# A change to a kernel

A Trainium2 kernel in raw Bass. Each change is traced through the code before it is run; then its result is given, and at the end why.

## The inputs

From the reference program:

~~~python
kernel_name = 'mk_adaln_d1_jaxref_r2_f5b9ad'
~~~

The reference program's inputs, by name, type and shape:

~~~text
L0_attn_x: float32 [2, 4096, 512]
L0_attn_win_f: float32 [2048, 512]
L0_attn_wconv_f: float32 [1024, 1, 4]
L0_attn_bconv_f: float32 [1024]
L0_attn_wx_f: float32 [64, 1024]
L0_attn_wdt_f: float32 [1024, 32]
L0_attn_bdt_f: float32 [1024]
L0_attn_Alog_f: float32 [1024, 16]
L0_attn_Dp_f: float32 [1024]
L0_attn_wout_f: float32 [512, 1024]
L0_attn_win_b: float32 [2048, 512]
L0_attn_wconv_b: float32 [1024, 1, 4]
L0_attn_bconv_b: float32 [1024]
L0_attn_wx_b: float32 [64, 1024]
L0_attn_wdt_b: float32 [1024, 32]
L0_attn_bdt_b: float32 [1024]
L0_attn_Alog_b: float32 [1024, 16]
L0_attn_Dp_b: float32 [1024]
L0_attn_wout_b: float32 [512, 1024]
L0_attn_wproj: float32 [512, 1024]
L0_attn_bproj: float32 [512]
L0_ffn_weight: float32 [512, 512]
L0_ffn_bias: float32 [512]
L0_c: float32 [2, 512]
L0_wmod: float32 [512, 3072]
~~~

## The kernel

This version passes the check below. Parts that the changes do not touch are left out, as marked.

~~~python
import concourse.bass as bass
from concourse import mybir
from contextlib import ExitStack
ACT = mybir.ActivationFunctionType
ALU = mybir.AluOpType
AX = mybir.AxisListType
EXP_LN = "natural_log_exp_and_others"
SILU = "silu_and_others"
f32 = mybir.dt.float32
u32 = mybir.dt.uint32
f8 = mybir.dt.float8e4
P = 128
D = 512
DI = 1024
N = 16
# ... lines 16 to 20 left out
T = 512
TT = T // P
KD = D // P
MT = DI // P
NQ = N // 2
POS = MT * NQ
CH_DIR = ROWS // T
CHUNKS = 2 * CH_DIR
# ... lines 29 to 36 left out
TURNED = (1, 5, 9)
ASIDE = (3, 4, 7, 11)
LATE = 3
SIDE = tuple(sorted(TURNED + ASIDE))
STRAIGHT = [n for n in range(N) if n not in SIDE]
NS, NA, NT = len(STRAIGHT), len(ASIDE), len(TURNED)
PLACES = 4
JOINS = {n: min(n // 2 + LATE, NQ - 1) for n in ASIDE}
HC, HR = 4, NA
KEPT_BEHIND = 4
AHEAD = 6
GROUP = 32
NG = P // GROUP
assert MT * NS % HC == 0 and SIDE[-1] + KEPT_BEHIND < N
GENERAL = [
    ("D1", (0,), 0), ("Z0", (1, 2), 1), ("O0", (2, 2, 3, 3, 4, 4, 5, 5), 0), ("O1", (6, 6, 7, 7, 9, 9, 10, 10), 0),
    ("D2", (7,), 1), ("Z1", (9, 10), 1), ("O2", (11, 11, 12, 12, 13, 13, 14, 14), 0), ("D3", (15,), 1),
    ("O3", (15, 15, 17, 17, 18, 18, 19, 19), 0), ("Z2", (17, 18), 1), ("U0", (20, 20), 1), ("U1", (21, 21), 0),
    ("D4", (23,), 1), ("C0", (24,), 0), ("Z3", (25, 26), 1), ("U2", (26, 26), 0), ("C1", (28,), 0),
# ... lines 56 to 58 left out
    ("X", (50, 51, 53, 54), 0), ("K", (56,), 1), ("D0", (56,), 0), ("Z7", (58, 59), 0), ("H0", (58,), 1),
# ... lines 60 to 62 left out
PER_TILE = [(f"Y{(j - 1) % MT}", (j * NQ,), OWN_BANK) for j in range(MT)]
PER_TILE += [(f"T{j * N + n}", (j * NQ + n // 2 + 1,), OWN_BANK) for j in range(MT) for n in TURNED]
# ... lines 65 to 71 left out
URGENT = [f"Z{j}" for j in range(MT)] + ["U3"]
SOON = [f"T{j * N + TURNED[-1]}" for j in range(MT)]
TAKE = {name: at[-1] + (2 if name[0] in "ZTUCDXK" and name not in SOON else 1) for name, at, bank in SCHEDULE}
assert all(TAKE[name] <= POS - 1 for name in TAKE)
BY_ACT = [name for name in sorted(AT, key=lambda name: (TAKE[name], name not in URGENT, NUM[name])) if name[0] != "Y"]
EVA = len(BY_ACT)
NUM_ACT = {name: e for e, name in enumerate(BY_ACT)}
GATED = {7: (("Z", 0),), 15: (("Z", 1),), 23: (("Z", 2),), 31: (("C", 0), ("Z", 3)), 39: (("C", 2), ("Z", 4)),
         47: (("C", 4), ("Z", 5)), 53: (("C", 6), ("Z", 6)), 63: (("Z", 7),)}
assert all(TAKE[f"{kind}{m + (kind == 'C')}"] < p + (kind == "Z") and (kind == "C" or p // NQ == m) for p in GATED for kind, m in GATED[p])
assert sorted(m for p in GATED for kind, m in GATED[p] if kind == "C") == list(range(0, MT, 2))
assert sorted(m for p in GATED for kind, m in GATED[p] if kind == "Z") == list(range(MT))
PROLOGUE = ([f"H{k}" for k in range(KD)] + [f"U{m}" for m in range(MT)] + ["X", "D0", "K"] + [f"H{k}'" for k in range(KD)] + ["G"])
PRO = len(PROLOGUE)
PRO_NUM = {name: e for e, name in enumerate(PROLOGUE)}
def made_in(i, name):
    if i == 0:
        return name[0] != "O" and name != f"Y{MT - 1}"
    if i == CHUNKS - 1:
        return name[0] not in "UCXKH" and name != "D0"
    return i < CHUNKS - 2 or name[0] != "H"
# ... lines 93 to 99 stand in the diff
def batch_of_chunk(c):
    return (0, 1, 1, 0)[c // CH_SEQ] if c < CHUNKS else 0
def scan_stage(nc, io, dram):
    with ExitStack() as ctx:
        sb = lambda name, shape, dt=f32: ctx.enter_context(nc.sbuf_tensor(name, shape, dt))
        ps = lambda name, shape: ctx.enter_context(nc.psum_tensor(name, shape, f32))
        sem = lambda name: ctx.enter_context(nc.semaphore(name))
        ident = sb("ident", [P, P])
        win_u, wtap = sb("win_u", [P, RING, KD, P]), sb("wtap", [P, RING, NG, GROUP])
        win_z, skip = sb("win_z", [P, 2, KD, P]), sb("skip", [P, 2, P])
        wx, wdt, comb = sb("wx", [P, MT, RANK + 2 * N]), sb("wdt", [RANK, DI]), sb("comb", [P, MT, D])
        bconv, bdt, A = sb("bconv", [P, MT]), sb("bdt", [P, MT]), sb("A", [P, 2, MT * N])
        mods, gains, no_bias = sb("mods", [P, NB, 2, KD]), sb("gains", [P, NB, 2, KD]), sb("no_bias", [P, 1])
        taps, gtaps, stack = sb("taps", [P, MT, TAPS]), sb("gtaps", [P, 2, MT * NG]), sb("stack", [P, GROUP])
        cT, bproj, skips = sb("cT", [P, KD, NB]), sb("bproj", [P, KD]), sb("skips", [P, 2, MT])
        sign, size = sb("sign", [P, KD, NB]), sb("size", [P, KD, NB])
        eps, row_stats, mv = sb("eps", [P, 1]), sb("row_stats", [P, TT, 6]), sb("mv", [P, TT, 2])
        rstd, nb = sb("rstd", [P, TT]), sb("nb", [P, TT])
        xin, tapped = comb[:, 0:TT, :], comb[:, TT:2 * TT, :]
        pre, hist = sb("pre", [P, 2, T]), sb("hist", [P, MT, HALO])
        outev = pre
# ... lines 121 to 124 left out
        Bb, Cb = sb("Bb", [P, N, T]), sb("Cb", [P, N, T])
        sp_a, sp_r = sb("sp_a", [P, T]), sb("sp_r", [P, T])
        delta, du = sb("delta", [P, 2, T]), sb("du", [P, 2, T])
        dBu = sb("dBu", [P, AHEAD, 2, T])
        hC, hR, turned = sb("hC", [P, HC, T]), sb("hR", [P, HR, T]), sb("turned", [P, NT, T])
        CT = sb("CT", [P, 2, TT, N])
        yt = sb("yt", [P, T])
        state = sb("state", [P, MT * N])
        wmod = dBu[:, 0:4].rearrange("p a b t -> p (a b t)").rearrange("p (k n) -> p k n", k=KD)
        wgain = hR
        wout = u[:, 1].rearrange("p m t -> p (m t)").rearrange("p (k n) -> p k n", k=KD)
        wproj = xin
        halves = lambda ap: ap.rearrange("p m n -> p (m n)").rearrange("p (k n) -> p k n", k=KD)
        wout_late, wproj_late = halves(comb[:, TT:TT + 2, :]), halves(comb[:, TT + 2:TT + 4, :])
        skip_diag = Cb[:, 0:4].rearrange("p n t -> p (n t)").rearrange("p (d m c) -> p d m c", d=2, m=MT)
        wtaps = Cb[:, 4:8].rearrange("p n t -> p (n t)").rearrange("p (d m c) -> p d m c", d=2, m=MT * NG)
        scans = ps("scans", [P, PLACES, T])
        dA = [scans[:, k, :] for k in range(PLACES)]
        yT = ps("yT", [P, T])
        bg = [ps("bg0", [P, T]), ps("bg1", [P, T]), ps("bg2", [P, T])]
        consts_made, cleared = sem("consts_made"), sem("cleared")
        x_loaded, wx_loaded, wdt_loaded = sem("x_loaded"), sem("wx_loaded"), sem("wdt_loaded")
        comb_loaded = [sem("comb_loaded0"), sem("comb_loaded1")]
        bconv_loaded, A_loaded, c_loaded, small_loaded = (sem("bconv_loaded"), sem("A_loaded"), sem("c_loaded"),
                                                          sem("small_loaded"))
        wmod_loaded, wgain_loaded = [sem(f"wmod_loaded{k}") for k in range(KD)], sem("wgain_loaded")
        wout_loaded, wout_late_loaded, wproj_late_loaded = (sem("wout_loaded"), sem("wout_late_loaded"),
                                                            sem("wproj_late_loaded"))
        silu_made, mod_mm, mods_made, gain_step = sem("silu_made"), sem("mod_mm"), sem("mods_made"), sem("gain_step")
        A_made, stack_made, wtaps_made, wtaps_stored = (sem("A_made"), sem("stack_made"), sem("wtaps_made"),
                                                        sem("wtaps_stored"))
# ... lines 156 to 161 stand in the diff
                                                  sem("tapped_loaded"))
        wz_loaded, sk_loaded = ([sem(f"wz_loaded{k}") for k in range(2)], [sem(f"sk_loaded{k}") for k in range(2)])
        B_loaded, C_loaded = ([sem(f"B_loaded{q}") for q in range(NQ)], [sem(f"C_loaded{q}") for q in range(NQ)])
        dbc_stored, out_stored = sem("dbc_stored"), [sem("out_stored0"), sem("out_stored1")]
        ln_done = sem("ln_done")
        bg_ready, bg_free = sem("bg_ready"), sem("bg_free")
        hist_made = sem("hist_made")
        u_made, z_made = sem("u_made"), sem("z_made")
        dl_exp, dl_ln, delta_made, du_made = sem("dl_exp"), sem("dl_ln"), sem("delta_made"), sem("du_made")
        dA_made, dBu_made, h_made = sem("dA_made"), sem("dBu_made"), sem("h_made")
        hR_made, hR_used, side_saved = sem("hR_made"), sem("hR_used"), sem("side_saved")
        hC_made, hC_used, state_saved = sem("hC_made"), sem("hC_used"), sem("state_saved")
        yT_taken, gated = sem("yT_taken"), sem("gated")
# ... lines 175 to 181 stand in the diff
        TAKEN_TO = [PRO + sum(len(names) for names in TAKEN[:i]) for i in range(CHUNKS + 1)]
        ALL_READY, ALL_FREED = MADE_TO[CHUNKS], TAKEN_TO[CHUNKS]
        def ready(i, name):
            return MADE_TO[i] + MADE[i].index(name) + 1 if i >= 0 and made_in(i, name) else MADE_TO[max(i, 0)]
        def freed(i, name):
            return TAKEN_TO[i] + TAKEN[i].index(name) + 1
        def user_of_bank_before(i, name):
            users = [other for other, _, bank in SCHEDULE if bank == BANK[name]]
            at = i * len(users) + users.index(name) - 1
# ... lines 191 to 202 stand in the diff
            def load_x(rows, row0, place=xin, there=x_loaded):
                for tt in range(TT):
                    sp.dma_start(place[:, tt, :], io[rows][row0 + tt * P:row0 + (tt + 1) * P, :]).then_inc(there, 16)
            def load_wu(d, m):
                sp.dma_start(win_u[:, m % RING].rearrange("p k c -> p (k c)"), io["win"][d, m]).then_inc(wu_loaded[m % RING], 16)
            def load_wt(d, m):
                sp.dma_start(wtap[:, m % RING].rearrange("p j c -> p (j c)"),
                             dram["wtap"][d, m]).then_inc(wt_loaded[m % RING], 16)
            def store_pre(par, m):
                sp.dma_start(dram["pre"][par, m][:, HALO:], pre[:, m % 2, :]).then_inc(pre_stored[m % 2], 16)
            def load_tapped(par, m):
                rows = dram["pre"][par, m].rearrange("(j c) w -> c j w", c=GROUP)
                for k in range(TAPS):
                    sp.dma_start(tapped[k * GROUP:(k + 1) * GROUP, :, :], rows[:, :, k:k + T]).then_inc(tapped_loaded, 16)
            def store_hist(par):
                sp.dma_start(dram["pre"][par].rearrange("m p w -> p m w")[:, :, 0:HALO], hist[:]).then_inc(hist_stored, 16)
            def load_comb(d, half):
                sp.dma_start(comb[:, half * TT:(half + 1) * TT, :],
                             dram["comb"][d][:, half * TT * D:(half + 1) * TT * D]).then_inc(comb_loaded[half], 16)
            def load_z(d, j):
                sp.dma_start(win_z[:, j % 2].rearrange("p k c -> p (k c)"), io["win"][d, MT + j]).then_inc(wz_loaded[j % 2], 16)
# ... lines 224 to 227 left out
            def load_late(w):
                pair, half = w % TT, w // TT
                sp.dma_start(wproj_late, io["wprojT"][D:2 * D, half * HALF_D:(half + 1) * HALF_D].rearrange(
                    "(k p) n -> p k n", p=P)).then_inc(wproj_late_loaded, 16)
                sp.dma_start(wout_late, io["wout"][1][:, pair * 2 * P:(pair + 1) * 2 * P].rearrange(
                    "(k p) n -> p k n", p=P)).then_inc(wout_late_loaded, 16)
            def load_BC(s, stored, last, turned, d):
                sp.dma_start(dram["bc"][s], dbc[RANK:RANK + 2 * N, :]).then_inc(dbc_stored, 16)
                sp.wait_ge(dbc_stored, stored)
                for q in range(NQ):
                    if last is not None:
                        sp.wait_ge(dBu_made, last * NQ + q + 1)
# ... lines 240 to 242 left out
                    if last is not None:
                        if 2 * q in ASIDE or 2 * q + 1 in ASIDE:
                            sp.wait_ge(hR_used, aside(last, 2 * q + 2) + R0)
                        else:
                            sp.wait_ge(hC_made, straight(last, 2 * q + 2))
                    src = dram["bc"][s][N + 2 * q:N + 2 * q + 2, :].rearrange("n t -> (n t)")
                    sp.dma_start(Cb[:, 2 * q:2 * q + 2, :].rearrange("p n t -> p (n t)"),
                                 src.partition_broadcast(P)).then_inc(C_loaded[q], 16)
                    if q == NQ - 3 and last is not None and turned is not None:
                        sp.wait_ge(bg_ready, turned)
                        load_comb(d, 0)
            def chunk(i, s, rows, row0, d, d1, d2):
                for p in range(POS):
                    j, g = p // NQ, i * MT + p // NQ
# ... lines 257 to 273 left out
                    if 1 <= i <= MT and p == COMB_LATE + 3:
                        pair, half = (i - 1) % TT, (i - 1) // TT
                        sp.wait_ge(comb_taken, MT + i)
                        sp.dma_start(dram["comb"][1].rearrange("p (m n) -> p m n", n=D)[:, 2 * pair:2 * pair + 2, half * HALF_D:(half + 1) * HALF_D],
# ... lines 278 to 282 left out
                    if p % NQ == 1 and j > 0:
# ... lines 284 to 370 left out
            for q in range(NQ):
                sp.wait_ge(B_loaded[q], 16 * CHUNKS)
                sp.wait_ge(C_loaded[q], 16 * CHUNKS)
            for k in range(RING):
                sp.wait_ge(wu_loaded[k], 16 * len(range(k, MT, RING)) * CHUNKS)
                sp.wait_ge(wt_loaded[k], 16 * len(range(k, MT, RING)) * (CHUNKS - 1))
            for k in range(2):
                sp.wait_ge(wz_loaded[k], 64 * CHUNKS)
                sp.wait_ge(sk_loaded[k], 64 * CHUNKS)
                sp.wait_ge(comb_loaded[k], 16 * (CHUNKS - 2 + k))
                sp.wait_ge(comb_stored[k], 8 * MT + (1 - k) * 16 * MT)
                sp.wait_ge(pre_stored[k], 64 * (CHUNKS - 1))
            sp.wait_ge(hist_stored, 16 * (CHUNKS - 1))
            sp.wait_ge(tapped_loaded, 16 * TAPS * MT * (CHUNKS - 1))
            sp.wait_ge(wdt_loaded, 32 * CHUNKS)
            sp.wait_ge(taps_loaded, 16)
            sp.wait_ge(bconv_loaded, 16 * (CHUNKS - 1))
            sp.wait_ge(wx_loaded, 16 * (CHUNKS - 1))
        @block.gpsimd
        def _(pool):
            pool.memset(ident[:], 0.0).then_inc(consts_made, 1)
            pool.wait_ge(consts_made, 1)
            pool.affine_select(out=ident[:], in_=ident[:], compare_op=ALU.not_equal, fill=1.0, base=0,
# ... lines 394 to 400 stand in the diff
            for k in range(TAPS):
                pool.wait_ge(stack_made, k + 1)
                pool.affine_select(out=stack[:], in_=stack[:], compare_op=ALU.not_equal, fill=1.0, base=-k * GROUP,
                                   pattern=[[-1, GROUP]], channel_multiplier=1).then_inc(stack_made, 1)
            pool.wait_ge(stack_made, TAPS + 1)
            pool.wait_ge(small_loaded, 48)
            for d in range(2):
                pool.tensor_tensor(wtaps[:, d], stack[:].unsqueeze(1).broadcast_to([P, MT * NG, GROUP]),
                                   gtaps[:, d].unsqueeze(2).broadcast_to([P, MT * NG, GROUP]),
                                   ALU.mult).then_inc(wtaps_made, 1)
            pool.memset(dbc[:], 0.0).then_inc(consts_made, 1)
            def steps(g, m, s, made):
                pool.wait_ge(dl_ln, g + 1)
                pool.tensor_tensor(delta[:, m % 2, :], sp_a[:], sp_r[:], ALU.add).then_inc(delta_made, 1)
                pool.wait_ge(delta_made, g + 1)
                if m == 0:
                    pool.wait_ge(u_made, made)
                pool.tensor_tensor(du[:, m % 2, :], delta[:, m % 2, :], u[:, s, m, :], ALU.mult).then_inc(du_made, 1)
            steps(0, 0, 0, MT)
            for i in range(CHUNKS):
                s = i % 2
                for j in range(MT):
                    g = i * MT + j
                    pool.wait_ge(du_made, g + 1)
                    for q in range(NQ):
                        p = j * NQ + q
                        pool.wait_ge(h_made, g * N + 2 * (q + 1 - AHEAD) + H0)
                        before, pair = divmod(g * NQ + q - AHEAD, NQ)
                        for n in (2 * pair, 2 * pair + 1):
                            if before >= 0 and n in SIDE:
                                pool.wait_ge(side_saved, side(before, n) + 1)
                            if before >= 0 and n in ASIDE:
                                pool.wait_ge(hR_made, aside(before, n) + 1)
                            if before >= 0 and n in TURNED:
                                pool.wait_ge(bg_ready, ready(before // MT, f"T{before % MT * N + n}"))
                        if j == 0:
                            pool.wait_ge(B_loaded[q], i * 16 + 16)
                        pool.tensor_tensor(dBu[:, ring(g, q)], Bb[:, 2 * q:2 * q + 2, :],
                                           du[:, j % 2, :].unsqueeze(1).broadcast_to([P, 2, T]),
                                           ALU.mult).then_inc(dBu_made, 1)
                        for n in ASIDE:
                            if q == JOINS[n]:
                                k = ASIDE.index(n)
                                pool.wait_ge(h_made, g * N + n + 1 + H0)
                                pool.wait_ge(hR_used, aside(g, n) + 1)
# ... lines 446 to 449 left out
                                pool.tensor_tensor(hR[:, k, :], dBu[:, ring(g, n // 2), n % 2, :], Cb[:, n, :], ALU.mult).then_inc(hR_made, 1)
                        if q == 6 and g + 1 < CHUNKS * MT:
                            m, ms = (j + 1, s) if j + 1 < MT else (0, 1 - s)
                            pool.wait_ge(dA_made, g * N + DU0)
                            pool.wait_ge(dBu_made, g * NQ + 1)
                            steps(g + 1, m, ms, i * MT + 2 * MT)
        @block.scalar
        def _(act):
# ... lines 458 to 473 left out
            def take_u(made, bank, c, m, stored):
# ... lines 475 to 482 left out
                act.mul(hist[:, m, :], bank[:, T - HALO:T], 1.0 if (c + 1) % CH_SEQ else 0.0).then_inc(hist_made, 1)
                act.copy(pre[:, m % 2, :], bank[:]).then_inc(bg_free, 1)
# ... lines 485 to 487 left out
            def silu_u(taken, m, count, s):
                act.wait_ge(bg_free, taken)
                both = u[:, s, m:m + count, :].rearrange("p m t -> p (m t)")
                act.activation(both, both, ACT.Silu).then_inc(u_made, count)
            def take_z(made, bank, g):
                act.wait_ge(bg_ready, made)
                act.wait_ge(gated, g + 1)
                act.copy(z[:], bank[:]).then_inc(bg_free, 1)
# ... lines 496 to 498 left out
            def take_dbc(made, bank):
                act.wait_ge(bg_ready, made)
                act.copy(dbc[0:RANK + 2 * N, :], bank[0:RANK + 2 * N, :]).then_inc(bg_free, 1)
            def take_CT(made, bank, slot):
                act.wait_ge(bg_ready, made)
                rows = bank[:].rearrange("p (t n) -> p t n", t=TT)
                act.copy(CT[:, slot], rows[:, :, RANK + N:RANK + 2 * N]).then_inc(bg_free, 1)
            def take_turned(made, bank, n, s):
                act.wait_ge(bg_ready, made)
                for tt in range(TT):
                    ins = act.mul(turned[:, TURNED.index(n), tt * P:(tt + 1) * P], bank[:, tt * P:(tt + 1) * P],
# ... lines 510 to 516 left out
                    act.wait_ge(pre_stored[tt], min(c, CHUNKS - 1) * 64)
                if tt == 0 and 2 <= c <= MT + 1:
                    act.wait_ge(comb_stored[0], 8 * MT + (c - 1) * 16)
                b = batch_of_chunk(c - 1)
                act.activation(outev[:, tt % 2, :], bank[:], ACT.Identity, scale=gains[:, b, 0, tt:tt + 1],
                               bias=gains[:, b, 1, tt:tt + 1] if c <= CH_DIR else no_bias[:, 0:1]).then_inc(bg_free, 1)
            def take_comb(w, bank):
                act.wait_ge(comb_mm, w + 1)
                if w >= MT:
                    act.wait_ge(pre_stored[0], (w - MT + 2) * 64)
                elif w >= 2:
                    act.wait_ge(comb_stored[w % 2], w // 2 * 16)
                act.copy(outev[:, w % 2 if w < MT else 0, :], bank[:]).then_inc(comb_taken, 1)
            def take_yT(g, last_read):
                act.wait_ge(hC_used, straight(g + 1, 0))
                act.wait_ge(bg_ready, last_read)
                act.copy(yt[:], yT[:]).then_inc(yT_taken, 1)
            def deviation(c):
                act.wait_ge(rows_made, c + 1)
                if c > 0:
                    act.wait_ge(ln_done, c * TT)
# ... lines 538 to 543 stand in the diff
                act.activation(place[:, tt, :], place[:, tt, :], ACT.Identity, scale=rstd[:, tt:tt + 1],
                               bias=nb[:, tt:tt + 1]).then_inc(ln_done, 1)
            def step_dA(g, i, j, n):
# ... lines 547 to 562 stand in the diff
                    if k == 0:
                        act.wait_ge(wdt_loaded, i * 32 + 64)
                    take_step(made, bank, g + 1, k)
                if kind == "O":
                    if k == 0 and i == 1:
                        act.wait_ge(gain_step, 4)
                    take_out(made, bank, i, k)
                if kind == "U":
                    take_u(made, bank, i + 1, k, i * 16 + 16)
                if kind == "C":
                    if k == 0:
                        act.wait_ge(bconv_loaded, i * 16 + 16)
                    take_conv(made, bank, k, 1 - s)
                if kind == "X":
                    act.wait_ge(dbc_stored, i * 16 + 16)
                    take_dbc(made, bank)
                if kind == "T":
                    take_turned(made, bank, k % N, s)
                if kind == "K":
                    take_CT(made, bank, 1 - s)
                if kind == "H":
# ... lines 584 to 593 left out
            act.mul(A[:], A[:], -1.0).then_inc(A_made, 1)
            act.wait_ge(consts_made, 3)
            act.wait_ge(small_loaded, 48)
            for d in range(2):
                for m in range(MT):
                    ins = act.mul(skip_diag[:, d, m, :], ident[:], skips[:, d, m:m + 1])
# ... lines 600 to 623 left out
                if m == MT - 2:
                    act.dma_start(wgain[:], io["wmod"][:, 2 * D:3 * D].rearrange("(k p) n -> p k n", p=P)).then_inc(wgain_loaded, 16)
                if m == MT - 1:
                    act.dma_start(wproj, io["wprojT"][0:D].rearrange("(k p) n -> p k n", p=P)).then_inc(wout_loaded, 16)
                    act.dma_start(wout, io["wout"][0].rearrange("(k p) n -> p k n", p=P)).then_inc(wout_loaded, 16)
            nc.scalar.preload_act_table_set(EXP_LN)
            act.wait_ge(consts_made, 4)
            act.wait_ge(cleared, 1)
            take_dbc(PRO_NUM["X"] + 1, bg[PRO_NUM["X"] % 3])
            act.wait_ge(wdt_loaded, 32)
            take_step(PRO_NUM["D0"] + 1, bg[PRO_NUM["D0"] % 3], 0, 0)
            take_CT(PRO_NUM["K"] + 1, bg[PRO_NUM["K"] % 3], 0)
            step_exp(PRO_NUM["D0"] + 1)
            step_ln(0)
            act.wait_ge(A_made, 2)
            for i in range(CHUNKS):
                s = i % 2
                act.wait_ge(bg_free, freed(i - 1, "K") if i > 0 else PRO_NUM["K"] + 1)
                for j in range(MT):
                    g = i * MT + j
                    m, ms = (j + 1, s) if j + 1 < MT else (0, 1 - s)
# ... lines 645 to 652 stand in the diff
                            step_exp(freed(i, f"D{m}"))
# ... lines 654 to 660 stand in the diff
                            if p == TAKE[name] and made_in(i, name):
                                take(name, i, s, g)
                        if p in GATED:
                            nc.scalar.preload_act_table_set(SILU)
                            for kind, k in GATED[p]:
                                if kind == "C" and i + 1 < CHUNKS:
                                    silu_u(freed(i, f"C{k + 1}"), k, 2, 1 - s)
                                if kind == "Z":
                                    silu_z(freed(i, f"Z{k}"))
                            nc.scalar.preload_act_table_set(EXP_LN)
                        for name in BY_ACT:
                            if p == TAKE[name] and name not in URGENT and made_in(i, name):
                                take(name, i, s, g)
                        for w in range(MT):
                            if i == 0 and p == COMB_AT[w] + 1:
                                take_comb(w, bg[BANK["O0"]])
                        if 1 <= i <= MT and p == COMB_LATE + 3:
# ... lines 678 to 683 stand in the diff
            take_yT(MT * CHUNKS - 1, ready(CHUNKS - 1, "Y6"))
            for tt in range(TT):
                take_out(ALL_READY + tt + 2, bg[tt % 2], CHUNKS, tt)
        @block.tensor
        def _(pe):
            def bank_free(i, name):
                c, before = user_of_bank_before(i, name)
                if i == 0 and name == "U1":
                    pe.wait_ge(comb_taken, MT)
                elif 1 <= i <= MT and name == "K":
                    pe.wait_ge(comb_taken, MT + i)
                elif before is not None and before[0] == "Y":
                    pe.wait_ge(gated, c * MT + (int(before[1:]) + 2 if before != "Y7" else 1))
                elif before is not None:
                    pe.wait_ge(bg_free, freed(c, before))
            def bank_free_before(e):
                if e >= 3:
                    pe.wait_ge(bg_free, e - 2)
            def transpose_x(bank, k, c, place=xin):
                pe.wait_ge(ln_done, c * TT + TT)
                for tt in range(TT):
                    ins = nc.tensor.matmul(bank[:, tt * P:(tt + 1) * P], place[:, tt, k * P:(k + 1) * P], ident[:],
# ... lines 706 to 732 left out
            def project_dbc(bank, c, s, ms):
# ... lines 734 to 736 left out
                for m in ms:
                    if c == 0:
                        pe.wait_ge(u_made, m + 1)
                    ins = nc.tensor.matmul(bank[0:RANK + 2 * N, :], wx[:, m, :], u[:, s, m, :],
# ... lines 741 to 748 left out
            def transpose_state(bank, g, n):
                pe.wait_ge(h_made, g * N + n + 1 + H0)
                for tt in range(TT):
                    ins = nc.tensor.matmul(bank[:, tt * P:(tt + 1) * P], dBu[:, ring(g, n // 2), n % 2, tt * P:(tt + 1) * P],
# ... lines 753 to 768 left out
            def add_state(product, first):
                for tt in range(TT):
                    ins = nc.tensor.matmul(yT[:, tt * P:(tt + 1) * P], product[:, tt * P:(tt + 1) * P], ident[:],
                                           start=first and tt == 0, stop=False, is_transpose=True, skip_group_check=True)
# ... lines 773 to 800 left out
            def background(i, s, p):
                for name, at, own in SCHEDULE:
                    bank, kind, k = bg[own], name[0], int(name[1:] or 0)
                    for piece in range(len(at)):
                        if at[piece] != p or not made_in(i, name):
                            continue
                        part = lambda count: range(count // len(at) * piece, count // len(at) * (piece + 1))
                        if piece == 0:
                            bank_free(i, name)
                        if kind == "Y":
                            j, sk = k, (i * 64 if k < MT - 1 else i * 64 - 64) + (k // 2) * 16 + 16
                            turn_back(bank, i * MT + p // NQ - 1, k, s if k < MT - 1 else 1 - s, sk,
                                      freed(i if k < MT - 1 else i - 1, f"T{k * N + TURNED[-1]}"))
                        if kind == "T":
                            transpose_state(bank, i * MT + k // N, k % N)
# ... lines 816 to 836 left out
            for k in range(KD):
                pe.wait_ge(wmod_loaded[k], 16)
                for m in range(2 * KD):
                    ins = nc.tensor.matmul(scans[:, 0, m * NB:(m + 1) * NB], wmod[:, k, m * P:(m + 1) * P], cT[:, k, :],
# ... lines 841 to 872 left out
            for i in range(CHUNKS):
                s = i % 2
                for j in range(MT):
                    g = i * MT + j
                    for q in range(NQ):
                        background(i, s, j * NQ + q)
                        for m in range(MT):
                            if i == 0 and j * NQ + q == COMB_AT[m]:
# ... lines 881 to 885 left out
                        if 1 <= i <= MT and j * NQ + q == COMB_LATE:
# ... lines 887 to 890 left out
                        for n in ASIDE:
                            if q == JOINS[n]:
                                pe.wait_ge(hR_made, aside(g, n + 1))
                                add_state(hR[:, ASIDE.index(n), :], False).then_inc(hR_used, 1)
                        for n in (2 * q, 2 * q + 1):
                            if n in STRAIGHT:
                                pe.wait_ge(hC_made, straight(g, n + 1))
                                add_state(hC[:, (j * NS + STRAIGHT.index(n)) % HC, :], n == 0).then_inc(hC_used, 1)
# ... lines 899 to 905 left out
        def _(dve):
            def gate(made, bank, g, m, s):
                dve.wait_ge(bg_ready, made)
                dve.wait_ge(z_made, g + 1 + Z0)
                nc.vector.tensor_tensor(u[:, s, m, :], bank[:], z[:], ALU.mult).then_inc(gated, 1)
            def read_rows(c, tt, place=xin):
# ... lines 912 to 917 left out
                nc.vector.bn_stats(row_stats[:, tt, :], place[:, tt, :]).then_inc(rows_read, 1)
            def add_rows(c):
                dve.wait_ge(rows_read, c * TT + TT)
                if c > 0:
                    dve.wait_ge(nb_made, c)
                for tt in range(TT):
                    ins = nc.vector.bn_aggr(mv[:, tt, :], row_stats[:, tt, :])
                ins.then_inc(rows_made, 1)
            def minus_mean(c):
                dve.wait_ge(rows_made, c + 1)
                dve.wait_ge(rstd_made, c + 1)
                if c > 0:
                    dve.wait_ge(ln_done, c * TT)
                nc.vector.scalar_tensor_tensor(nb[:], mv[:, :, 0], -1.0, rstd[:], ALU.mult, ALU.mult).then_inc(nb_made, 1)
# ... lines 932 to 935 left out
            minus_mean(0)
            dve.wait_ge(mod_mm, 1)
            raw = scans[:, 0, 0:2 * KD * NB].rearrange("p (m b) -> p m b", b=NB)
# ... lines 939 to 945 left out
            minus_mean(1)
# ... lines 947 to 963 left out
            def take_gains(bank):
                dve.wait_ge(bg_ready, PRO)
                raw = bank[:, 0:KD * NB].rearrange("p (m b) -> p m b", b=NB)
                nc.vector.tensor_scalar(sign[:], raw, 0.0, 2.0, ALU.is_ge, ALU.mult).then_inc(gain_step, 1)
                nc.vector.tensor_scalar(size[:].bitcast(u32), raw.bitcast(u32), 0x7FFFFFFF, None,
                                        ALU.bitwise_and).then_inc(bg_free, 1)
            def make_gains():
                by_column = lambda ap: ap.rearrange("p k b -> p b k")
                dve.wait_ge(bg_free, PRO)
                nc.vector.tensor_scalar(size[:], size[:], 0.25, None, ALU.max).then_inc(gain_step, 1)
                dve.wait_ge(gain_step, 2)
                nc.vector.scalar_tensor_tensor(gains[:, :, 0, :], by_column(sign[:]), -1.0, by_column(size[:]), ALU.add,
                                               ALU.mult).then_inc(gain_step, 1)
                dve.wait_ge(gain_step, 3)
                dve.wait_ge(small_loaded, 48)
                nc.vector.tensor_tensor(gains[:, :, 1, :], gains[:, :, 0, :], bproj[:].unsqueeze(1).broadcast_to([P, NB, KD]),
                                        ALU.mult).then_inc(gain_step, 1)
            for i in range(CHUNKS):
                s = i % 2
                for j in range(MT):
# ... lines 984 to 989 stand in the diff
                            take_gains(bg[PRO_NUM["G"] % 3])
                        if g == 0 and q == 5:
                            make_gains()
                        for tt in range(TT):
                            if p == STATS_AT[tt] and i + 2 < CHUNKS:
# ... lines 995 to 1003 stand in the diff
                            c = j * N + n
                            dve.wait_ge(dA_made, g * N + n + 1 + DU0)
                            to = dBu[:, ring(g, q), k, :] if n in SIDE else place(n)[:]
                            nc.vector.tensor_tensor_scan(to, place(n)[:], dBu[:, ring(g, q), k, :],
                                                         state[:, c:c + 1] if i % CH_SEQ else 0.0, ALU.mult, ALU.add).then_inc(h_made, 1)
                        if q == 1 and g > 0:
                            name = f"Y{(j - 1) % MT}"
                            gate(ready(i, name), bg[OWN_BANK], g - 1, (j - 1) % MT, s if j else 1 - s)
                        pair = (2 * q, 2 * q + 1)
                        own = [n for n in pair if n in STRAIGHT]
                        for n in own:
# ... lines 1015 to 1032 stand in the diff
    HALF = PAIRS // NB
    SLOTS = 4
    with ExitStack() as ctx:
        sb = lambda name, shape, dt=f32: ctx.enter_context(nc.sbuf_tensor(name, shape, dt))
        ps = lambda name, shape: ctx.enter_context(nc.psum_tensor(name, shape, f32))
        sem = lambda name: ctx.enter_context(nc.semaphore(name))
        ident = sb("f_ident", [P, P])
        cT, cB = sb("f_cT", [P, KD, NB]), sb("f_cB", [P, NB, KD, P])
        wmod, row = sb("f_wmod", [P, KD, 3 * D]), sb("f_row", [P, D])
        SC, SH, GB, GBB = range(4)
        tab, tmp = sb("f_tab", [P, NB, 4, D]), sb("f_tmp", [P, 2, D])
        wq, wT = sb("f_wq", [P, KD, D]), sb("f_wT", [P, NB, KD, D])
        xr, pf, pb = (sb("f_x", [P, SLOTS, 2, D]), sb("f_pf", [P, SLOTS, KD, 2 * P]), sb("f_pb", [P, SLOTS, KD, 2 * P]))
        turned = sb("f_turned", [P, 2, KD, 2 * P])
        x1, nrm = sb("f_x1", [P, SLOTS, 2, D]), sb("f_nrm", [P, 2, 2, D])
        stats, mv = sb("f_st", [P, 2, 6]), sb("f_mv", [P, 2, 2])
        rstd, minus_rstd, nb = sb("f_rstd", [P, 2]), sb("f_minus_rstd", [P, 2]), sb("f_nb", [P, 2])
        scale = sb("f_scale", [P, 2, 4 * NBLK])
        ratio, grid = sb("f_ratio", [P, 4 * D]), sb("f_grid", [P, 4 * D], f8)
        xd, xdT = sb("f_xd", [P, 2, 2, D]), sb("f_xdT", [P, 2, KD, P])
        res = sb("f_res", [P, 2, 2, D])
        eps, below, pad = sb("f_eps", [P, 1]), sb("f_below", [P, 1]), sb("f_pad", [P, 1])
        spare, act_spare = sb("f_spare", [P, 1]), sb("f_act_spare", [P, 1])
        pt, po, both = ps("f_pt", [P, 2, D]), ps("f_po", [P, 2, D]), ps("f_both", [P, 2, D])
        per = ps("f_per", [P, 3, 4 * NBLK])
        amax, own, rscale = per[:, 0, :], per[:, 1, :], per[:, 2, :]
# ... lines 1059 to 1065 left out
        bn_made, stats_made, log_made, rstd_made = sem("f_bn"), sem("f_stats"), sem("f_log"), sem("f_rstd_made")
        negated, nb_made, nrm_made, scaled, h_made = (sem("f_negated"), sem("f_nb_made"), sem("f_nrm_made"),
# ... lines 1068 to 1094 left out
        def _(sp):
# ... lines 1096 to 1099 left out
            def share(direction, g):
                first = (1 + direction * CH_DIR + g // 2) * KD
                cols = slice(g % 2 * 2 * P, (g % 2 + 1) * 2 * P)
                return dram["part"][first:first + KD, :, cols].rearrange("k p t -> p k t")
# ... lines 1104 to 1125 left out
        def _(pool):
# ... lines 1127 to 1134 left out
            def modulate(r, a, b):
# ... lines 1136 to 1138 left out
                pool.tensor_tensor(nrm[:, a % 2], nrm[:, a % 2], by_row(b, SH), ALU.add).then_inc(h_made, 1)
# ... lines 1140 to 1159 left out
        def _(act):
# ... lines 1161 to 1163 left out
            for b in range(NB):
                ins = act.copy(cB[:, b], cT[:, :, b].unsqueeze(2).broadcast_to([P, KD, P]))
# ... lines 1166 to 1169 left out
            act.copy(act_spare[:], eps[:])
            act.activation(grid[:], ratio[:], ACT.Identity, bias=below[:, 0:1], saturate=False).then_inc(w_grid, 1)
            def normalize(r, a):
                act.wait_ge(stats_made, r + 1)
                wait_past(act, nrm_made, r)
                act.activation(rstd[:], mv[:, :, 1], ACT.Ln, bias=eps[:, 0:1]).then_inc(log_made, 1)
                act.wait_ge(log_made, r + 1)
                act.activation(rstd[:], rstd[:], ACT.Exp, scale=-0.5).then_inc(rstd_made, 1)
                act.wait_ge(rstd_made, r + 1)
                act.mul(minus_rstd[:], rstd[:], -1.0).then_inc(negated, 1)
                act.wait_ge(negated, r + 1)
                for t in range(2):
                    ins = act.mul(nb[:, t:t + 1], mv[:, t, 0:1], minus_rstd[:, t:t + 1])
                ins.then_inc(nb_made, 1)
                act.wait_ge(nb_made, r + 1)
                wait_past(act, ratio_made, r - 1)
                for t in range(2):
                    ins = act.activation(nrm[:, a % 2, t, :], x1[:, a % SLOTS, t, :], ACT.Identity, scale=rstd[:, t:t + 1],
                                         bias=nb[:, t:t + 1])
                ins.then_inc(nrm_made, 1)
            def turn(r, a):
# ... lines 1191 to 1193 left out
                act.copy(turned[:, a % 2], pb[:, s, :, ::-1]).then_inc(turned_made, 1)
            def step(r, a, batch):
# ... lines 1196 to 1201 left out
                act.copy(act_spare[:], eps[:])
# ... lines 1203 to 1205 left out
                for t in range(2):
                    act.wait_ge(xdT_mm, 2 * r + (t + 1))
                    wait_past(act, ffn_mm, 2 * r - 1 + t)
                    act.copy(xdT[:, t].rearrange("p k c -> p (k c)"), pt[:, t, :]).then_inc(xdT_made, 1)
# ... lines 1210 to 1274 left out
        def _(dve):
# ... lines 1276 to 1286 left out
            then_wait(nc.vector.tensor_scalar(own[:, 0:nw], amax[:, 0:nw], GRID / FP6_MAX, GRID * 1e-30, ALU.mult, ALU.max))
            then_wait(nc.vector.reciprocal(rscale[:, 0:nw], own[:, 0:nw]))
# ... lines 1289 to 1291 left out
            def residual(r, a):
# ... lines 1293 to 1303 left out
                wait_past(dve, nb_made, r)
                nc.vector.memset(pad[:], 0.0)
                for t in range(2):
                    ins = nc.vector.bn_aggr(mv[:, t, :], stats[:, t, :])
# ... lines 1308 to 1343 left out
            def divide(r, a):
                src, n = nrm[:, a % 2].rearrange("p t n -> p (t n)"), 2 * NBLK
                dve.wait_ge(h_made, r + 1)
# ... lines 1347 to 1350 left out
                nc.vector.tensor_scalar(own[:, 0:n], amax[:, 0:n], GRID / FP6_MAX, GRID * 1e-30, ALU.mult,
                                        ALU.max).then_inc(own_made, 1)
                dve.wait_ge(own_made, r + 1)
                nc.vector.reciprocal(rscale[:, 0:n], own[:, 0:n]).then_inc(rscale_made, 1)
# ... lines 1355 to 1369 left out
def program(nc, io, out):
    dram = {
# ... lines 1372 to 1375 left out
        "bc": nc.dram_tensor("bc_scratch", (2, 2 * N, T), f32).ap(),
# ... lines 1377 to 1380 left out
def kernel(**inputs):
# ... lines 1382 to 1385 left out
    both = lambda name: [a[f"L0_attn_{name}_f"], a[f"L0_attn_{name}_b"]]
    columns = lambda w: w.reshape(MT, P, -1).transpose(1, 0, 2)
    layouts = {
# ... lines 1389 to 1401 left out
        "Alog": np.stack([columns(w).reshape(P, MT * N) for w in both("Alog")], 1),
# ... lines 1403 to 1418 left out
~~~

## The check

Each version is built for the chip and then run in the instruction-level simulator with its race detector on. The run must end, and the outputs must be finite and agree with the reference within bounds. A version can fail by a data race, a semaphore race, a deadlock, NaN or inf, wrong values, a read of memory that it has not written, or a refusal by the build. The simulator fills memory that was never written with NaN and refuses most reads of bytes that still belong to an earlier tile.

## Change 1, to the kernel above

~~~diff
--- before.py
+++ after.py
@@ -93,7 +93,7 @@
 RING = 2
 NORM_POS = 54
 SCALE, SHIFT = 0, 1
-STATS_AT, RSTD_AT, NB_AT = (24, 32, 32, 40), 44, 48
+STATS_AT, RSTD_AT = (24, 32, 32, 40), 44
 COMB_AT, COMB_LATE = [3 + 2 * m for m in range(MT)], 52
 HALF_D = D // 2
 assert COMB_AT[-1] + 1 < AT["U1"][0] and AT["Z6"][-1] < COMB_LATE < AT["K"][0]
@@ -156,6 +156,7 @@
         skip_made, skip_stored = sem("skip_made"), sem("skip_stored")
         rows_read, rows_made, log_made, rstd_made, nb_made = (sem("rows_read"), sem("rows_made"), sem("log_made"),
                                                               sem("rstd_made"), sem("nb_made"))
+        mean_scaled = sem("mean_scaled")
         comb_mm, comb_taken, comb_stored = sem("comb_mm"), sem("comb_taken"), [sem("comb_stored0"), sem("comb_stored1")]
         wu_loaded, wt_loaded = ([sem(f"wu_loaded{k}") for k in range(RING)], [sem(f"wt_loaded{k}") for k in range(RING)])
         pre_stored, hist_stored, tapped_loaded = ([sem("pre_stored0"), sem("pre_stored1")], sem("hist_stored"),
@@ -175,7 +176,7 @@
         taps_loaded, conv_added = sem("taps_loaded"), sem("conv_added")
         second_loaded = sem("second_loaded")
         block = ctx.enter_context(nc.Block())
-        H0, C0, U0, R0, S0, Z0, Y0, DU0 = 2 * AHEAD, HC, HC, HR, 2, 1, 1, 1
+        H0, C0, U0, R0, Z0, Y0, DU0 = 2 * AHEAD, HC, HC, HR, 1, 1, 1
         MADE = [[name for name in BY_END if made_in(i, name)] for i in range(CHUNKS)]
         TAKEN = [[name for name in BY_ACT if made_in(i, name)] for i in range(CHUNKS)]
         MADE_TO = [PRO + sum(len(names) for names in MADE[:i]) for i in range(CHUNKS + 1)]
@@ -191,12 +192,12 @@
             while at >= 0 and not made_in(at // len(users), users[at % len(users)]):
                 at -= 1
             return (at // len(users), users[at % len(users)]) if at >= 0 else (-1, None)
+        KEEPING = [q for q in range(NQ) if 2 * q in STRAIGHT or 2 * q + 1 in STRAIGHT]
+        KEPT = len(KEEPING)
         straight = lambda g, n: g * NS + (len([k for k in STRAIGHT if k < n]) + C0)
         aside = lambda g, n: g * NA + len([k for k in ASIDE if k < n])
         side = lambda g, n: g * len(SIDE) + len([k for k in SIDE if k < n])
         ring = lambda g, q: (g * NQ + q) % AHEAD
-        KEEPING = [q for q in range(NQ) if 2 * q in STRAIGHT or 2 * q + 1 in STRAIGHT]
-        kept = lambda g, q: g * len(KEEPING) + len([k for k in KEEPING if k < q])
         place = lambda n: dA[n % PLACES]
         @block.sync
         def _(sp):
@@ -394,7 +395,7 @@
                                pattern=[[-1, P]], channel_multiplier=1).then_inc(consts_made, 1)
             pool.memset(eps[:], EPS)
             pool.memset(no_bias[:], 0.0).then_inc(consts_made, 1)
-            for started, count in ((h_made, H0), (hC_made, C0), (hC_used, U0), (hR_used, R0), (state_saved, S0),
+            for started, count in ((h_made, H0), (hC_made, C0), (hC_used, U0), (hR_used, R0),
                                    (z_made, Z0), (hist_made, 1), (dA_made, DU0), (gated, Y0), (yT_taken, Y0)):
                 pool.sem_inc(started, count)
             pool.memset(stack[:], 0.0).then_inc(stack_made, 1)
@@ -538,6 +539,13 @@
                 act.activation(rstd[:], mv[:, :, 1], ACT.Ln, bias=eps[:, 0:1]).then_inc(log_made, 1)
                 act.wait_ge(log_made, c + 1)
                 act.activation(rstd[:], rstd[:], ACT.Exp, scale=-0.5).then_inc(rstd_made, 1)
+            def minus_mean(c):
+                act.wait_ge(rstd_made, c + 1)
+                for tt in range(TT):
+                    ins = act.mul(nb[:, tt:tt + 1], mv[:, tt, 0:1], rstd[:, tt:tt + 1])
+                ins.then_inc(mean_scaled, 1)
+                act.wait_ge(mean_scaled, c - 1)
+                act.mul(nb[:], nb[:], -1.0).then_inc(nb_made, 1)
             def normalize(c, tt, place=xin):
                 if tt == 0:
                     act.wait_ge(nb_made, c + 1)
@@ -547,16 +555,27 @@
                 before, tile = (n - PLACES, g) if n >= PLACES else (n - PLACES + N, g - 1)
                 if before in STRAIGHT:
                     act.wait_ge(hC_made, straight(tile, before + 1))
-                    if before % 2 == 0 and before + 1 in STRAIGHT:
-                        act.wait_ge(state_saved, kept(tile, before // 2 + 1) + S0)
+                    if tile >= 0:
+                        act.wait_ge(state_saved, tile * KEPT + len([k for k in KEEPING if k <= before // 2]))
                 else:
                     act.wait_ge(h_made, tile * N + before + 1 + H0)
                 act.activation(place(n)[:], delta[:, j % 2, :], ACT.Exp,
                                scale=A[:, i // CH_DIR, j * N + n:j * N + n + 1]).then_inc(dA_made, 1)
-            def keep_state(g, j, n):
-                if n in SIDE:
-                    act.wait_ge(h_made, g * N + n + 1 + H0)
-                    act.copy(state[:, j * N + n:j * N + n + 1], dBu[:, ring(g, n // 2), n % 2, T - 1:T]).then_inc(side_saved, 1)
+            def keep_states(g, q):
+                pair, c = (2 * q, 2 * q + 1), g % MT * N + 2 * q
+                if q in KEEPING:
+                    act.wait_ge(hC_made, straight(g, 2 * q + 2))
+                if pair[0] in SIDE or pair[1] in SIDE:
+                    act.wait_ge(h_made, g * N + 2 * q + 2 + H0)
+                if pair[0] in STRAIGHT and pair[1] in STRAIGHT:
+                    first = pair[0] % PLACES
+                    act.copy(state[:, c:c + 2], scans[:, first:first + 2, T - 1]).then_inc(state_saved, 1)
+                for n in pair:
+                    if n in STRAIGHT and not (pair[0] in STRAIGHT and pair[1] in STRAIGHT):
+                        act.copy(state[:, c + n % 2:c + n % 2 + 1], place(n)[:, T - 1:T]).then_inc(state_saved, 1)
+                for n in pair:
+                    if n in SIDE:
+                        act.copy(state[:, c + n % 2:c + n % 2 + 1], dBu[:, ring(g, q), n % 2, T - 1:T]).then_inc(side_saved, 1)
             def take(name, i, s, g):
                 kind, k, made, bank = name[0], int(name[1:] or 0), ready(i, name), bg[BANK[name]]
                 if kind == "D":
@@ -645,8 +664,10 @@
                     act.wait_ge(delta_made, g + 1)
                     for q in range(NQ):
                         p = j * NQ + q
+                        behind = g * NQ + q - KEPT_BEHIND // 2
+                        if behind >= 0:
+                            keep_states(behind // NQ, behind % NQ)
                         step_dA(g, i, j, 2 * q)
-                        keep_state(g, j, 2 * q - KEPT_BEHIND)
                         if q == 1 and g > 0:
                             take_yT(g - 1, ready(i - 1, "Y6") if j == 0 else ready(i, f"Y{(j - 2) % MT}"))
                         if p == TAKE[f"D{m}"] + 1 and made_in(i, f"D{m}"):
@@ -654,7 +675,6 @@
                         if p == TAKE[f"D{m}"] + 2 and made_in(i, f"D{m}"):
                             step_ln(g + 1)
                         step_dA(g, i, j, 2 * q + 1)
-                        keep_state(g, j, 2 * q + 1 - KEPT_BEHIND)
                         if g == 0 and q == 1:
                             act.wait_ge(bg_free, PRO)
                         for name in URGENT:
@@ -678,6 +698,8 @@
                             take_comb(MT + i - 1, bg[BANK["Z6"]])
                         if p == RSTD_AT and i + 2 < CHUNKS:
                             deviation(i + 2)
+                        if p == RSTD_AT + 1 and i + 2 < CHUNKS:
+                            minus_mean(i + 2)
                         for tt in range(TT):
                             if p == NORM_POS + tt and i + 2 < CHUNKS:
                                 normalize(i + 2, tt)
@@ -984,6 +1006,7 @@
                     g = i * MT + j
                     if i % CH_SEQ:
                         dve.wait_ge(side_saved, side(g - MT + 1, 0))
+                        dve.wait_ge(state_saved, (g - MT + 1) * KEPT)
                     for q in range(NQ):
                         p = j * NQ + q
                         if g == 0 and q == 1:
@@ -995,9 +1018,6 @@
                                 read_rows(i + 2, tt)
                         if p == STATS_AT[-1] and i + 2 < CHUNKS:
                             add_rows(i + 2)
-                        if p == NB_AT and i + 2 < CHUNKS:
-                            minus_mean(i + 2)
-                        dve.wait_ge(state_saved, kept(g, q) + S0)
                         dve.wait_ge(dBu_made, g * NQ + q + 1)
                         for k in range(2):
                             n = 2 * q + k
@@ -1015,18 +1035,11 @@
                             c = j * N + n
                             dve.wait_ge(h_made, g * N + n + 1 + H0)
                             bank = place(n)
-                            if len(own) == 1:
-                                nc.vector.tensor_copy(state[:, c:c + 1], bank[:, T - 1:T]).then_inc(state_saved, 1)
                             dve.wait_ge(hC_used, straight(g, n) - C0 + 1)
                             if j == 0 and n == own[0]:
                                 dve.wait_ge(C_loaded[q], i * 16 + 16)
                             nc.vector.tensor_tensor(hC[:, (j * NS + STRAIGHT.index(n)) % HC, :], bank[:],
                                                     Cb[:, n, :], ALU.mult).then_inc(hC_made, 1)
-                            if n == pair[0]:
-                                dve.wait_ge(h_made, g * N + n + 2 + H0)
-                            if n == pair[0] and len(own) == 2:
-                                nc.vector.tensor_copy(state[:, c:c + 2],
-                                                      scans[:, n % PLACES:n % PLACES + 2, T - 1]).then_inc(state_saved, 1)
             gate(ALL_READY + 1, bg[OWN_BANK], MT * CHUNKS - 1, MT - 1, 1)
 def final_stage(nc, io, dram, out):
     PAIRS = ROWS // (2 * P)
~~~

### Trace

1. The diff, hunk by hunk.
- `NB_AT` is dropped.
- New semaphore `mean_scaled`.
- `S0` is dropped.
- `KEEPING` moves up, `KEPT = len(KEEPING)` is added, `kept` is removed.
- Pool no longer pre-increments `state_saved`.
- New ScalarE `minus_mean(c)`: reads `mv`, `rstd`, writes `nb`; semaphores `rstd_made`, `mean_scaled`, `nb_made`.
- `step_dA` gets a new `state_saved` wait; `keep_states(g, q)` replaces `keep_state`, copying from `scans` (PSUM) and `dBu` into `state`.
- `keep_states` is called two pairs behind, before `step_dA`; both `keep_state` calls go.
- ScalarE calls `minus_mean(i + 2)` at `p == 45`.
- VectorE gains a `state_saved` wait per tile, loses `minus_mean(i + 2)`, the per-pair `state_saved` wait, both state copies and one `h_made` wait.

2. Constants. `SIDE = (1, 3, 4, 5, 7, 9, 11)`, so `STRAIGHT = [0, 2, 6, 8, 10, 12, 13, 14, 15]`, `NS = 9`. The pairs: q0 (0 straight, 1 side), q1 (2, 3 side), q2 (both side), q3 (6, 7 side), q4 (8, 9 side), q5 (10, 11 side), q6 and q7 both straight. `KEEPING = [0, 1, 3, 4, 5, 6, 7]`, `KEPT = 7`.

3. Does `keep_states` raise `state_saved` once per keeping pair? Mixed pairs give one copy, q6 and q7 give one two-column copy, q2 none. That is 7 per tile, equal to `KEPT`. `side_saved` still rises 7 times per tile in the order 1, 3, 4, 5, 7, 9, 11.

4. The wait in `step_dA`. At g=0, q=2, `behind = 0`: `keep_states(0, 0)` makes `state_saved` 1. Then n=4 has `before = 0`, tile 0, and waits for 0·7 + 1 = 1, met by that copy. n=5 has `before = 1`, a side state, and waits `h_made`. At g=1, q=0, `behind = 6`: `keep_states(0, 6)` is the sixth increment; n=0 has `before = 12`, tile 0, count of k ≤ 6 is 6; n=1 has `before = 13`, also 6. At g=1, q=1 the count is 7 for `before` 14 and 15. At g=0, q=0 and 1 the tile is −1 and the wait is skipped, as `behind < 0` skips the copy. Every overwrite of a bank that ScalarE has just copied from waits for that copy's completion.

5. Does ScalarE read a `scans` bank while VectorE uses it? The Trainium skill, PSUM — Partial Sum Buffer, counts two engines on one bank and quadrant as a collision, reads included. Each place is 512 fp32, one bank. `act.wait_ge(hC_made, straight(g, 2 * q + 2))` covers VectorE's last read of the straight banks of the pair: for g=0, q=0 it is 1 + 4 = 5, the first product after the start value 4; for q=6 it is 7 + 4 = 11, after states 12 and 13. VectorE next touches that bank only after `dve.wait_ge(dA_made, g * N + n + 1 + DU0)`, which follows the copy by step 4. The operand `scans[:, first:first + 2, T - 1]` is fp32 in PSUM, which ScalarE may read; the skill's SBUF — State Buffer page reports ScalarE reads with a step of one 2 KiB row as reaching the next bank. No collision arises.

6. Side copies from `dBu`. `act.wait_ge(h_made, g * N + 2 * q + 2 + H0)` covers both scans of the pair. Pool's refill of that ring slot still waits `side_saved >= side(before, n) + 1`, six pairs later, while the copy comes two pairs later: no cycle.

7. Removed VectorE waits. The scan reads `state[:, c:c + 1]` written one chunk earlier, at tile g − 8. The new wait `(g - MT + 1) * KEPT` at g=8 is 7, reached at g=1, q=1. The later overwrite of `state` follows the scan's read through `hC_made` or `h_made`. The dropped `h_made >= g * N + n + 2 + H0` guarded the two-column copy, which is gone, and for q6 and q7 `n + 1` has its own wait. The last two pairs of the final tile are never saved, and nothing printed waits for them.

8. Can ScalarE's wait on `hC_made` deadlock? The product for pair q needs `dA_made` for that pair, issued two steps earlier on ScalarE, and `hC_used` four products back. `step_dA` in the same step holds `hC_made >= straight(tile, before + 1)`; for q6 the new wait asks for state 13 one instruction earlier than n=1 does, and state 13 does not depend on the n=0 exponential. The chain is open.

9. The new `minus_mean`, outer ordering. The prologue calls `minus_mean(0)` and `minus_mean(1)` stay on VectorE, so `nb_made` is 2 before the loop. The ScalarE version first runs at i=0 with c=2. `act.wait_ge(rstd_made, 3)` follows `deviation(2)`, which waited `rows_made >= 3` and `ln_done >= 8`. So `mv` is written, and the earlier `normalize` reads of `nb` are complete. `add_rows(3)` waits `nb_made >= 3` before rewriting `mv`, and `normalize(2, 0)` waits for the same value.

10. The inner wait `act.wait_ge(mean_scaled, c - 1)` looks short beside the `c + 1` of its neighbours. Is it met before the four multiplies finish? `mean_scaled` starts at 0, is not in Pool's pre-increment list, and VectorE's version never raises it. At c=2 the last multiply raises it to 1 and the wait is 1. At c=3 it goes to 2 and the wait is 2. At the last call, c = CHUNKS − 1, it is the (CHUNKS − 2)th increment and the wait is CHUNKS − 2. The offset is exact. The increment is attached to the fourth multiply only; the PSUM page of the skill states that ScalarE's queue is strict FIFO and that an increment attached to an engine instruction fires on its completion. The in-place negation therefore reads `nb` after the writes.

11. Values. `nb = -(mean * rstd)` replaces `(mean * -1) * rstd`, the same number. The scale is a `[128, 1]` SBUF pointer, legal for ScalarE. The next `deviation` overwrites `rstd` only after `ln_done`, which follows `nb_made`. Both names `minus_mean` live in separate engine functions. `nb_made` now has two incrementing engines, but ScalarE's first comes after `ln_done >= 8`, itself after `normalize(1)` took `nb_made >= 2`.

12. Remaining places. `NB_AT`, `S0` and `kept` have no use left in the printed lines. One semaphore is added against the 256 on the core, of which some are reserved; the full count cannot be formed from the printed lines. The moved side copy now precedes `step_dA` and waits for both scans of the pair; neither scan needs a later exponential. Lines 446 to 449 on Pool are left out.

13. Weighing. No fault follows from the printed lines. The riskiest new access is ScalarE's read of the `scans` banks in `keep_states`, closed on one side by `act.wait_ge(hC_made, straight(g, 2 * q + 2))` and on the other by the `state_saved` wait in `step_dA`; next is the negation of `nb`, closed by `mean_scaled >= c - 1`. The version is expected to pass.

Verdict before the run: it passes the check (chance of passing: 80 in 100).

### Result

The version passed the check. It also gave the right result on a Trainium2 chip.

## Why change 1 passed

A near version failed with a data race:

~~~text
PsumBankConflict: PSUM bank conflict (core 0): Activation READ(scans) and the earlier DVE READ(scans) both use PSUM bank 2, partitions 0-31, and nothing orders them: the earlier instruction is DVE instruction #75 and engine Activation is only synchronized with DVE instructions through #74.
Prior Instruction I-82883 : DVE TensorTensor wait:S[C_loaded1]>=16 out=[dt.float32@hC_set+512:[[2048, 128], [1, 512]]] in=[dt.float32@scans_set+1024:[[2048, 128], [1, 512]], dt.float32@Cb_set+1024:[[8192, 128], [1, 512]]] op=AluOpType.mult  update:S[hC_made]++1
[cut]
~~~

From that version to this one:

~~~diff
--- before.py
+++ after.py
@@ -564,5 +564,8 @@
             def keep_states(g, q):
                 pair, c = (2 * q, 2 * q + 1), g % MT * N + 2 * q
-                act.wait_ge(h_made, g * N + 2 * q + 2 + H0)
+                if q in KEEPING:
+                    act.wait_ge(hC_made, straight(g, 2 * q + 2))
+                if pair[0] in SIDE or pair[1] in SIDE:
+                    act.wait_ge(h_made, g * N + 2 * q + 2 + H0)
                 if pair[0] in STRAIGHT and pair[1] in STRAIGHT:
                     first = pair[0] % PLACES
~~~

The exposed place is ScalarE's new read of the `scans` banks in `keep_states`. The rule comes from the Trainium skill, "PSUM — Partial Sum Buffer": two engines on one bank and quadrant at once collide, reads against reads included. The message applies the same rule.

The near version waited only on `h_made`, which orders the copy after the two scans of the pair but not after the `hC` product that VectorE issues next. The message names that product: I-82883 waits on `C_loaded1`, reads `scans_set+1024` (place 2, state 2, pair q=1) and raises `hC_made`. ScalarE was synchronized through #74, likely the scan of state 3, one short of #75. The ScalarE read is likely the copy from `place(n)[:, T - 1:T]`.

This version adds `act.wait_ge(hC_made, straight(g, 2 * q + 2))`. At g=0, q=1 it asks for 2 + 4 = 6, which the product for state 2 supplies. The `h_made` wait remains for pairs that hold a side state. In the kernel before the change the straight copies stood on VectorE itself, so no second engine read those banks there.

The other side is closed by the `state_saved` wait in `step_dA`, which holds the next exponential, and through `dA_made` the next scan, until the copy completes. Removing that wait: not run.

The trace in hindsight. The forecast was right. Step 5 decided it: it named the bank collision and closed it with the `hC_made` wait, which the near version's message confirms as needed.

In step 7 "The last two pairs of the final tile are never saved, and nothing printed waits for them" holds, in step 8 "`hC_used` four products back" is correct, and the counts of 5 and 11 in step 5 stand.

Steps 9 and 11 relied on left-out prologue lines for the calls of `normalize` that raise `ln_done` to 8; step 12 noted the left-out Pool lines and the uncounted semaphores. The pass settles the deadlock doubt of step 8 and the `c - 1` offset.

To carry over. When a read of a PSUM bank moves from VectorE to ScalarE, check that its wait covers VectorE's last access to that bank, reads included, and not only the instruction that wrote the data.
